# Quantised attention block followed by shared and top-4 routed experts

A Trainium2 kernel in raw Bass, and a series of changes to it. Each change is traced through the code, then its result is given.

The kernel runs five engine programs that are ordered only by counted semaphores, and it cuts nearly all of its on-chip buffers by hand from one tensor `mem`, so that later phases lie on the words of earlier ones. A first phase normalises the rows of `x`, projects keys and values in `GK` groups of four tiles, rounds them to 8 bits, splits the keys into bf16 parts and moves them with transposing DMAs from the sync engine. The `pairs` loops then compute attention and store the rows of `x1` and `xn2`, and the early functions finish these steps, choose the top experts and run the shared expert for `SHARED` tiles. The routed phase gathers listed rows into four `xg` buffers. It multiplies them with expert weights from a ring of `RING` slots and adds the scaled result `y[l]` to `out` by accumulating DMAs that alternate between the semaphores `added[0]` and `added[1]`.

## The inputs

The reference program's inputs, by name, type and shape:

~~~text
x: float32 [4, 512, 512]
ctx_2048: float32 [4, 512, 512]
L0_xattn_Wq: float32 [512, 512]
L0_xattn_bq: float32 [512]
L0_xattn_Wkv: float32 [512, 1024]
L0_xattn_bkv: float32 [1024]
L0_xattn_Wp: float32 [512, 512]
L0_xattn_bp: float32 [512]
L0_ffn_router_w: float32 [32, 512]
L0_ffn_expert_bias: float32 [32]
L0_ffn_gate_w: float32 [32, 256, 512]
L0_ffn_up_w: float32 [32, 256, 512]
L0_ffn_down_w: float32 [32, 512, 256]
L0_ffn_shared_gate_w: float32 [256, 512]
L0_ffn_shared_up_w: float32 [256, 512]
L0_ffn_shared_down_w: float32 [512, 256]
~~~

## The kernel

This version passes the check below. Parts that the changes do not touch are left out, as marked.

~~~python
import math
from contextlib import ExitStack
import concourse.bass as bass
from concourse import mybir
F32 = mybir.dt.float32
BF16 = mybir.dt.bfloat16
F16 = mybir.dt.float16
I32 = mybir.dt.int32
U32 = mybir.dt.uint32
I8 = mybir.dt.int8
U8 = mybir.dt.uint8
U16 = mybir.dt.uint16
ACT = mybir.ActivationFunctionType
ALU = mybir.AluOpType
AX = mybir.AxisListType
P = 128
ROUND = 1.5 * 2.0 ** 23
def attention_and_experts(nc, x, ctx_in, wq, wkv, wp, biases, bv, router, ebias, moe_w, out):
    T, D = x.shape
    TK = ctx_in.shape[0]
    DC = D // P
    HD = 32
    H = D // HD
    TT = T // P
    KT = TK // P
    GK = KT // DC
    E = router.shape[1] // DC
    I = D // 2
    TOP = 4
    EW = moe_w.shape[2]
    HALF = TK // 2
    LAG = 7
    BEHIND = 3
    OUT_AT = (9, 10, 11, 13, 14)
    NS = 4
    SURE = T * TOP // P
    RT = SURE + E
    NT = RT + 8
    RING = 8
    FREE_RING = 5
    SHARED = TT
    LIST_AT = (9, 10, 11, 12)
    AHEAD = 2
    SHARED_PIECES = 4
    SHARED_AT = (5, 6, 7, 8)
    QSCALE = 1.0 / math.sqrt(HD)
    LN255 = math.log(255.0)
    EPS = 1e-5
    PAIR = 2 * H
    xn2_dram = nc.dram_tensor("xn2_dram", (T, D + E), F32, kind="Internal").ap()
    xn_dram = nc.dram_tensor("xn_dram", (T, D), F32, kind="Internal").ap()
    with ExitStack() as es:
        def sb(name, shape, dt):
            return es.enter_context(nc.sbuf_tensor(name, shape, dt))
        psS = [es.enter_context(nc.psum_tensor(f"psS{c}", [P, HALF], F32)) for c in range(2)]
        psAV = [es.enter_context(nc.psum_tensor(f"psAV{c}", [P, D], F32)) for c in range(2)]
        psT = es.enter_context(nc.psum_tensor("psT", [P, D], F32))
        psP = es.enter_context(nc.psum_tensor("psP", [P, D], F32))
# ... lines 59 to 73 left out
        WORDS = 50900
        mem = sb("mem", [P, WORDS], F32)
        at = [0]
        def cut(words, dt=F32):
            a = mem[:, at[0]:at[0] + words]
            at[0] += words
            assert at[0] <= WORDS, at[0]
            return a if dt == F32 else a.bitcast(dt)
# ... lines 82 to 105 left out
        Z = [cut(H) for _ in range(2)]
        x1_stats = cut(8)
        x1_sum, x1_squares, minus_mean = x1_stats[:, 0:1], x1_stats[:, 1:2], x1_stats[:, 2:3]
        M = cut(2 * NS)
        NB = cut(NS)
        phase_start = at[0]
        ct = [cut(D) for _ in range(4)]
        cT = cut(DC * 4 * P).rearrange("p (c t) -> p c t", c=DC)
        vTb = mem[:, phase_start:phase_start + DC * TK // 2].bitcast(BF16).rearrange("p (c t) -> p c t", c=DC)
        bias_at = H * TK // 2
        bias_sb = mem[0:1, bias_at:bias_at + 3 * D]
        bias_rows = mem[0:1, bias_at + 3 * D:bias_at + 3 * 3 * D].bitcast(BF16)[:, 0:9 * D].rearrange(
            "p (r n) -> p r n", r=3)
        vT = cut(DC * TK).rearrange("p (c t) -> p c t", c=DC)
        vT8 = cut(DC * TK // 4, I8).rearrange("p (c t) -> p c t", c=DC)
        ks = [cut(D) for _ in range(2)]
        behind_keys = at[0]
        k8 = cut(D // 4, I8)
        kr = cut(D)
        kamax, ksc, krc = cut(H), cut(H), cut(H)
        kst = [cut(H * P // 2, BF16).rearrange("p (h j d) -> p h j d", h=H, j=4) for _ in range(2)]
        wkv_sb = cut(DC * 2 * D).rearrange("p (c n) -> p c n", c=DC)
        x_buf = (xt, xr, cut(D), logits[:].rearrange("p t e -> p (t e)"))
        qT0 = mem[:, at[0] - H * P // 2:at[0]].bitcast(BF16).rearrange("p (h q) -> p h q", h=H)
        assert H * P // 2 == 2 * D
        at[0] = phase_start
        pb = [cut(TK // 2, BF16).rearrange("p (j b q) -> p j b q", b=2, q=P) for _ in range(NS)]
        S = [cut(TK) for _ in range(NS)]
        an = cut(D)
        anT = cut(D).rearrange("p (c t) -> p c t", c=DC)
        x1 = cut(D)
        xn2 = cut(D)
        at[0] = behind_keys
        p8 = [cut(TK // 4, U8) for _ in range(NS)]
        pT = [cut(TK // 4, U16) for _ in range(NS)]
        xn2T = cut(D).rearrange("p (c t) -> p c t", c=DC)
        qT = [qT0, cut(H * P // 2, BF16).rearrange("p (h q) -> p h q", h=H)]
        assert at[0] <= WORDS - H * P // 2
        at[0] = 0
        MU = 4
        shared_w = cut(EW)
        xg = [cut(D + E) for _ in range(MU)]
        xT = [cut(D).rearrange("p (c t) -> p c t", c=DC) for _ in range(2)]
        gu = [cut(2 * I) for _ in range(2)]
        sg = [cut(I) for _ in range(2)]
        hid = [cut(I) for _ in range(2)]
        hT = [cut(I).rearrange("p (c t) -> p c t", c=I // P) for _ in range(2)]
        y_all = cut(MU * D)
        y = [y_all[:, l * D:(l + 1) * D] for l in range(MU)]
        assert at[0] <= 12 * TK // 2
        absl, ex, u, lnu, inv, score, sel, full, prod, share = (
            cut(TT * E).rearrange("p (t e) -> p t e", t=TT) for _ in range(10))
        onehot = [cut(TT * E).rearrange("p (t e) -> p t e", t=TT) for _ in range(TOP)]
# ... lines 159 to 169 left out
        ends_col = cut(1)
        passed_hot = cut(NT // 2, BF16)
        te_sb = cut(NT, I32)
        changes = cut(NT)
# ... lines 174 to 197 left out
        def bank_of(k):
            return psAV[0][:] if isinstance(k, int) and k <= AHEAD else bankT
# ... lines 200 to 205 left out
        def sem(name):
            return es.enter_context(nc.semaphore(name))
# ... lines 208 to 326 left out
        def due(value):
            return not isinstance(value, int) or value > 0
        def apart(eng, value):
            if not isinstance(value, int):
                eng.sem_inc(passed, 1)
        def there(t):
            return not isinstance(t, int) or 0 <= t < TT
        def within(n):
            return not isinstance(n, int) or 0 <= n < TT * H
        block = es.enter_context(nc.Block())
        def bc(ap, n):
            return ap.unsqueeze(2).to_broadcast([P, ap.shape[1], n])
        def hv(ap):
            return ap.rearrange("p (h d) -> p h d", h=H)
        def query_bank(t):
            return psS[1][:, D:2 * D] if isinstance(t, int) and t == 0 else psP[:]
# ... lines 343 to 404 left out
        def pe_step(pe, tt, l):
# ... lines 406 to 431 left out
            if within(n - 1):
                if isinstance(n, int) and n == 1:
                    for b in range(2):
                        pe.wait_ge(keys_moved[b], 16 * KT // 2)
                scores(1, n - 1, p if h else 1 - p, (h - 1) % H)
            if h == 2:
# ... lines 438 to 504 left out
        def dve_stats(dve, t, b):
            dve.wait_ge(x_in, 16 * (t + 1))
            if due(t):
                dve.wait_ge(ln_ag, t)
            nc.vector.bn_stats(bst, x_buf[b]).then_inc(ln_bn, 1)
        def dve_scale(dve, t):
            if not there(t):
                return
            dve.wait_ge(query_mm, t + 1)
            nc.vector.tensor_reduce(amax, hv(query_bank(t)), AX.X, ALU.max, apply_absolute_value=True).then_inc(q_amax, 1)
        def dve_whole(dve, t, p):
            if not there(t):
# ... lines 517 to 572 left out
        def pool_normal(pool, t, b):
            pool.wait_ge(ln_root[0], 3 * t + 3)
            apart(pool, t + 1)
            nc.gpsimd.tensor_scalar(x_buf[b], x_buf[b], rstd[0], shift[0], ALU.mult, ALU.add).then_inc(xn_ready, 1)
        def pool_scale(pool, t, p):
            pool.wait_ge(q_amax, t + 1)
            apart(pool, t + 1)
            nc.gpsimd.tensor_scalar(sq[p], amax, QSCALE / 127.0, 1e-8, ALU.mult, ALU.max).then_inc(q_scale, 1)
            pool.wait_ge(q_scale, t + 1)
            apart(pool, t + 1)
# ... lines 583 to 642 left out
        def rows(ap, t):
            return ap[t * P:(t + 1) * P, :] if isinstance(t, int) else ap[bass.ds(t * P, P), :]
# ... lines 645 to 698 left out
        def keyed(ap):
            return ap.rearrange("p (j q b) -> p j b q", b=2, q=P)
        def by_parity(ap):
            return ap.rearrange("p (j b q) -> p j b q", b=2, q=P)
        def pairs(eng, step):
            for l in range(PAIR):
                step(eng, 0, l)
            with eng.Fori(1, TT // 2 - 1) as tt:
                for l in range(PAIR):
                    step(eng, tt, l)
            for l in range(PAIR):
                step(eng, TT // 2 - 1, l)
        def pool_constants(pool):
# ... lines 712 to 718 left out
            pool.wait_ge(r_iota, 5)
            nc.gpsimd.tensor_copy(count[:], count_i[:]).then_inc(r_iota, 1)
            nc.gpsimd.tensor_copy(part[:], part_i[:]).then_inc(r_iota, 1)
            pool.wait_ge(r_iota, 7)
            nc.gpsimd.tensor_copy(count_h[:], count[:]).then_inc(r_iota, 1)
        def pe_tokens(pe, k, l):
            pe.wait_ge(own_in[l], 16 * (k // MU + 1))
# ... lines 726 to 733 left out
            last.then_inc(tokens_tr, 1)
        def pe_hidden(pe, k, o):
            pe.wait_ge(h_ready, k + 1)
            if due(k):
                pe.wait_ge(hT_ready, k)
            if isinstance(k, int) and k == 0:
                pe.wait_ge(q8_ready, TT)
                pe.wait_ge(logits_cp, TT - 2)
            if isinstance(k, int) and k == 1:
                pe.wait_ge(logits_cp, TT)
            for c in range(I // P):
                last = nc.tensor.transpose(bankH[:, c * P:(c + 1) * P], hid[o][:, c * P:(c + 1) * P], ident[:])
            last.then_inc(h_tr, 1)
        def pe_up(pe, k, o, w, seen=None, xo=None):
            pe.wait_ge(xT_ready, (k if seen is None else seen) + 1)
            if due(k - 1):
                pe.wait_ge(gu_ready, k - 1)
            for c in range(DC):
                last = nc.tensor.matmul(bankG[o], xT[o if xo is None else xo][:, c, :], w(c * 2 * I, 2 * I), start=(c == 0), stop=(c == DC - 1))
            last.then_inc(gu_mm, 1)
        def pe_down(pe, k, o, w):
            pe.wait_ge(hT_ready, k + 1)
            if due(k - 1):
                pe.wait_ge(y_ready, k - 1)
            for c in range(I // P):
                last = nc.tensor.matmul(bankY[o], hT[o][:, c, :], w(DC * 2 * I + c * D, D),
                                        start=(c == 0), stop=(c == I // P - 1))
            last.then_inc(down_mm, 1)
        def act_tokens(act, k, o):
            act.wait_ge(tokens_tr, k + 1)
            if due(k - 1):
                act.wait_ge(gu_mm, k - 1)
            nc.scalar.activation(xT[o].rearrange("p c t -> p (c t)"), bank_of(k), ACT.Copy).then_inc(xT_ready, 1)
        def act_hidden(act, k, o):
            act.wait_ge(h_tr, k + 1)
            if due(k - 1):
                act.wait_ge(down_mm, k - 1)
            nc.scalar.activation(hT[o].rearrange("p c t -> p (c t)"), bankH, ACT.Copy).then_inc(hT_ready, 1)
# ... lines 772 to 776 left out
        def dve_gate(dve, k, o):
            dve.wait_ge(gu_mm, k + 1)
            if due(k - 1):
                dve.wait_ge(silu_ready, k - 1)
            nc.vector.tensor_scalar(gu[o], bankG[o], 7.0, -7.0, ALU.min, ALU.max).then_inc(gu_ready, 1)
        def dve_hid(dve, k, o):
            dve.wait_ge(silu_ready, k + 1)
# ... lines 784 to 786 left out
        def shared_weights(at0, n):
            return shared_w[:, at0:at0 + n]
# ... lines 789 to 835 left out
        def pe_ends(pe):
            pe.wait_ge(r_ends, 1)
            nc.tensor.transpose(bankX[0:E, E:E + P], ends, ident[:]).then_inc(r_totals, 1)
        def pe_experts(pe):
            pe.wait_ge(r_ends, 2)
            nc.tensor.matmul(bankX[:, E + P:E + P + NT], onesb[0:E, :], passed_hot[0:E, :],
                             start=True, stop=True).then_inc(r_totals, 1)
# ... lines 843 to 887 left out
        def dve_early(dve):
            done = [0]
            def then(instruction):
                done[0] += 1
                instruction.then_inc(r_chain, 1)
                if due(done[0]):
                    dve.wait_ge(r_chain, done[0])
            v_ = nc.vector
            def gate(k):
                dve_gate(dve, k, k % 2)
            def hidden(k):
                dve_hid(dve, k, k % 2)
            def tokens(k):
                dve.wait_ge(tokens_tr, k + 1)
                nc.vector.tensor_copy(xT[k].rearrange("p c t -> p (c t)"), bank_of(k)).then_inc(xT_ready, 1)
            for l in range(PAIR):
                dve_step(dve, TT // 2, l)
# ... lines 905 to 915 left out
            dve.wait_ge(r_exp, 1)
            v_.tensor_scalar(u, ex, 1.0, None, ALU.add).then_inc(r_plus, 1)
            dve.wait_ge(r_plus, 1)
            then(v_.tensor_scalar(full, u, -1.0, None, ALU.add))
# ... lines 920 to 931 left out
            for t in range(TT):
                v_.max(top8[:, t, :], sel[:, t, :]).then_inc(s_top, 1)
            hidden(2)
            dve.wait_ge(s_top, TT)
# ... lines 936 to 999 left out
            for j in range(TOP):
# ... lines 1001 to 1005 left out
                if j == 0:
                    dve.wait_ge(r_totals, 2)
                    then(v_.tensor_copy(ends_col[0:E, :], bankX[0:E, E:E + 1]))
                    v_.tensor_scalar(passed_hot[0:E, :], count[0:E, 0:NT], ends_col[0:E, :], None, ALU.is_ge).then_inc(r_ends, 1)
            gate(12)
            hidden(12)
            dve.wait_ge(listed, TOP)
            then(v_.tensor_scalar(pad_of, bankL, 0.0, 2.0 * T, ALU.is_equal, ALU.mult))
            v_.scalar_tensor_tensor(rows_sb, bankL, -1.0, pad_of, ALU.add, ALU.add).then_inc(rows_ready, 1)
            then(v_.tensor_scalar(extraf, ends[:, E - 1:E], 0.5, -SURE / 2.0 + 0.25, ALU.mult, ALU.add))
            then(v_.tensor_scalar(extraf, extraf, ROUND, ROUND, ALU.add, ALU.subtract))
            then(v_.tensor_scalar(extraf, extraf, 0.0, None, ALU.max))
            v_.tensor_copy(extra_sb, extraf).then_inc(r_extra, 1)
            v_.tensor_copy(ends_i, ends).then_inc(r_extra, 1)
            gate(13)
            hidden(13)
            dve.wait_ge(r_totals, 3)
            then(v_.tensor_scalar(te_sb, bankX[:, E + P:E + P + NT], E - 1.0, None, ALU.min))
            then(v_.memset(changes[:, 0:1], 0.0))
            then(v_.tensor_tensor(changes[:, 1:NT], te_sb[:, 1:NT], te_sb[:, 0:NT - 1], ALU.not_equal))
            v_.tensor_scalar(after_changes, changes, 16.0, None, ALU.mult).then_inc(te_ready, 1)
            gate(14)
            hidden(14)
            gate(15)
            hidden(15)
        def load_expert(sp, e, s, piece):
            words = slice(piece * EW // 2, (piece + 1) * EW // 2)
            sp.dma_start(ring[:, s * EW + words.start:s * EW + words.stop], moe_w[e, :, words]).then_inc(expert_in[s], 16)
        def sp_early(sp):
            def tokens(k):
                sp.dma_start(xg[k % MU][:, 0:D], rows(xn2_dram, k)[:, 0:D]).then_inc(own_in[k % MU], 16)
            for l in range(PAIR):
                sp_step(sp, TT // 2, l)
                if l == 5:
                    for k in range(AHEAD):
                        sp.wait_ge(tokens_tr, k + 1)
                        tokens(k + MU)
            sp.wait_ge(x1_stored, 16 * TT)
            sp.wait_ge(xn2_stored, 16 * TT)
            sp.wait_ge(av_done, TT * H)
            sp.wait_ge(router_mm, TT)
            sp.wait_ge(logits_cp, TT)
            for k in range(AHEAD, SHARED):
                if k + MU < SHARED:
                    sp.wait_ge(tokens_tr, k + 1)
                    tokens(k + MU)
                if k < AHEAD + FREE_RING:
                    for piece in range(2):
                        load_expert(sp, k - AHEAD, k - AHEAD, piece)
                if k == 5:
                    sp.wait_ge(share_ready, 1)
                    sp.dma_start(xn2_dram[:, D:D + E].rearrange("(t p) e -> p t e", p=P), share).then_inc(share_stored, 16)
            for s in range(FREE_RING):
                sp.wait_ge(expert_in[s], 32)
                sp.sem_inc(expert_there, 1)
            sp.wait_ge(listed, TOP)
            for s in range(FREE_RING, RING):
                for piece in range(2):
                    load_expert(sp, s, s, piece)
        def sp_experts(sp):
            for s in range(FREE_RING, RING):
                sp.wait_ge(expert_in[s], 32)
                sp.sem_inc(expert_there, 1)
            sp.wait_ge(r_extra, 2)
            for e in range(RING, E):
                s = e % RING
                done = sp.value_load(ends_i[0:1, e - RING:e - RING + 1], min_val=0, max_val=RT) + SHARED
                sp.wait_ge(down_mm, done)
                apart(sp, done)
                load_expert(sp, e, s, 0)
                if e > RING:
                    sp.wait_ge(expert_in[(e - 1) % RING], 32 * ((e - 1) // RING + 1))
                    sp.sem_inc(expert_there, 1)
                sp.wait_ge(down_mm, done + 1)
                apart(sp, done)
                load_expert(sp, e, s, 1)
            sp.wait_ge(expert_in[(E - 1) % RING], 32 * ((E - 1) // RING + 1))
            sp.sem_inc(expert_there, 1)
        def sp_end(sp):
            extra = sp.value_load(extra_sb[0:1, 0:1], min_val=0, max_val=E // 2)
            end = extra * 2 + (SHARED + SURE)
            for j in range(2):
                sp.wait_ge(added[j], 16 * extra + 8 * SURE)
                apart(sp, end)
        FIRST = SHARED // MU
        BY_PE = MU - 1
        GROUPS = SURE // MU
        def column(ap, k):
            return ap[:, k:k + 1] if isinstance(k, int) else ap[:, bass.ds(k, 1)]
        def later(kk, l):
            return not isinstance(kk, int) or MU * kk + l > SHARED
        def routed(eng, step, tail):
# ... lines 1098 to 1110 left out
        def pool_gather(pool, l, list_column):
            nc.gpsimd.indirect_dma_start(out=xg[l], out_offset=None, in_=xn2_dram,
                                         in_offset=bass.IndirectOffsetOnAxis(list_column, 0),
                                         bounds_check=T - 1, oob_is_err=False).then_inc(tokens_in[l], 16)
        def pool_add(pool, out_rows, values, landed):
            nc.gpsimd.indirect_dma_start(out=out, out_offset=bass.IndirectOffsetOnAxis(out_rows, 0),
                                         in_=values, in_offset=None, compute_op=ALU.add,
                                         bounds_check=T - 1, oob_is_err=False).then_inc(landed, 16)
        def pool_gather_next(pool, kk, l):
            k = MU * kk + l
            pool.wait_ge(share_kept, k - SHARED + 1)
            apart(pool, k)
            if isinstance(kk, int):
                if k - SHARED < BY_PE:
                    pool.wait_ge(tokens_tr, k + 1)
                pool_gather(pool, l, rows_sb[:, k - SHARED + MU:k - SHARED + MU + 1])
            else:
                pool.wait_ge(next_rows_ready, k - SHARED - 2 * MU + 2)
                apart(pool, k)
                pool_gather(pool, l, next_rows[l])
        def turns(kk, l):
            return 2 * (kk - FIRST) + l // 2
        def pool_step_routed(pool, kk, l):
            k = MU * kk + l
            if not later(kk, l):
                pool.wait_ge(te_ready, 1)
            changed = pool.value_load(column(after_changes[0:1, :], k - SHARED), min_val=0, max_val=16)
            if isinstance(kk, int) and l < BY_PE - 1:
                for n in ((0, 1), (2,))[l]:
                    pool_gather_next(pool, kk, n)
            pool_gather_next(pool, kk + (l + BY_PE) // MU, (l + BY_PE) % MU)
            pool.wait_ge(y_ready, k + 1)
            apart(pool, k)
            own = l % 2
            pool.wait_ge(tile_rows_ready, k - SHARED + 1)
            apart(pool, k)
            if due(turns(kk, l)):
                pool.wait_ge(added[own], 16 * turns(kk, l))
                apart(pool, k)
            if isinstance(kk, int) and l in (1, 2):
                pool.wait_ge(added[1 - own], 16)
            elif later(kk, l):
                pool.wait_ge(added[1 - own], changed + 16 * (turns(kk, l) + own - 1))
                pool.sem_inc(passed, 1)
            pool_add(pool, tile_rows[l], y[l], added[own])
        def pool_tail(pool, end):
            for j in range(2):
                pool.wait_ge(added[j], 8 * (end - SHARED))
                apart(pool, end)
            for l in range(MU):
                pool.wait_ge(tokens_in[l], 16 * ((end - SHARED + MU + BY_PE + MU - 1 - l) // MU))
                apart(pool, end)
        def pool_early(pool):
            def add(k):
                pool.wait_ge(y_ready, k + 1)
                pool.wait_ge(x1_stored, 16 * (k + 1))
                pool_add(pool, own_rows[:, k:k + 1], y[k % 2], y_stored[k % 2])
            for l in range(PAIR):
# ... lines 1169 to 1181 left out
        def pool_routed(pool):
            for o in range(2):
                pool.wait_ge(y_stored[o], 16 * SHARED // 2)
            routed(pool, pool_step_routed, pool_tail)
        def expert_of(eng, k):
            return eng.value_load(column(te_sb[0:1, :], k - SHARED), min_val=0, max_val=E - 1)
        def weights_of(e):
            return lambda at0, n: ring[:, bass.ds((e % RING) * EW + at0, n)]
        def pe_gathered(pe, kk, l):
            pe.wait_ge(tokens_in[l], 16 * (kk - FIRST + 1))
            pe.wait_ge(xT_ready, MU * kk + l)
            for c in range(DC):
                last = nc.tensor.transpose(bankT[:, c * P:(c + 1) * P], xg[l][:, c * P:(c + 1) * P], ident[:])
            last.then_inc(tokens_tr, 1)
        def pe_up_around(pe, k, w, stationary, between):
            pe.wait_ge(xT_ready, k + 1)
            pe.wait_ge(gu_ready, k - 1)
            o = between[1]
            for c in range(DC):
                if c == DC // 2 and between[0]:
                    pe_hidden(pe, k - 1, 1 - o)
                last = nc.tensor.matmul(bankG[o], stationary[:, c, :], w(c * 2 * I, 2 * I), start=(c == 0), stop=(c == DC - 1))
            last.then_inc(gu_mm, 1)
        def pe_routed(pe, kk, l):
            k, o, b = MU * kk + l, l % 2, (l - 1) % 2
            by_pe = isinstance(kk, int) and l < BY_PE
            if not later(kk, l):
                pe.wait_ge(te_ready, 1)
            e = expert_of(pe, k)
            if later(kk, l):
                w_before = weights_of(expert_of(pe, k - 1))
            else:
                pe_gathered(pe, kk, l)
            if isinstance(kk, int) and l + 1 < BY_PE:
                pe_gathered(pe, kk, l + 1)
            pe.wait_ge(expert_there, e + 1)
            pe_up_around(pe, k, weights_of(e), xT[o] if by_pe else xT_routed[l], (later(kk, l), o))
            if later(kk, l):
                pe_down(pe, k - 1, b, w_before)
        def pe_end(pe, end):
            last_weights = weights_of(expert_of(pe, end - 1))
            pe_hidden(pe, end - 1, 1)
            pe_down(pe, end - 1, 1, last_weights)
        def act_place(act, kk, l, pieces):
            k, i = MU * kk + l, l % 2
            whole = xT_routed[l].rearrange("p c (t b) -> p c t b", t=4)
            for piece in pieces:
                if piece == 0:
                    act.wait_ge(turned, k - SHARED - BY_PE + 1)
                    if isinstance(kk, int) and k - SHARED < BY_PE + MU:
                        act.wait_ge(down_mm, SHARED)
                    else:
                        act.wait_ge(gu_mm, k - MU + 1)
                    nc.scalar.activation(xT_routed[l].rearrange("p c t -> p (c t)"),
                                         blocks[i].rearrange("p c t b -> p (c t b)"), ACT.Copy).then_inc(placed, 1)
                else:
                    g, j = (piece - 1) // 2, (piece - 1) % 2
                    to, of = slice(32 * (2 * g + j), 32 * (2 * g + j + 1)), slice(32 * (2 * g + 1 - j), 32 * (2 * g + 2 - j))
                    if piece == 1:
                        act.wait_ge(placed, 4 * (k - SHARED - BY_PE) + 1)
                    last = piece == 4
                    nc.scalar.activation(whole[to, :, 1 - j::2, :], blocks[i][of, :, j::2, :],
                                         ACT.Copy).then_inc(xT_ready if last else placed, 1)
        def act_routed(act, kk, l):
            k, o, b = MU * kk + l, l % 2, (l - 1) % 2
            n = (kk + (l + 2) // MU, (l + 2) % MU)
            if not later(kk, l):
                act_tokens(act, k, o)
            if isinstance(kk, int) and l + 1 < BY_PE:
                act_tokens(act, k + 1, b)
            if later(kk, l):
                act_hidden(act, k - 1, b)
            if later(kk, l):
                act_place(act, n[0], n[1], (0, 1))
            act_silu(act, k, o)
            if later(kk, l):
                act_place(act, n[0], n[1], (2, 3, 4))
        def act_end(act, end):
            act_hidden(act, end - 1, 1)
        def dve_routed_out(dve, kk, l):
            k, o = MU * kk + l, l % 2
            dve.wait_ge(down_mm, k + 1)
            if not isinstance(kk, int):
                dve.wait_ge(added[o], 16 * (turns(kk, l) - (l != MU - 1)))
            elif l < 2:
                dve.wait_ge(y_stored[o], 16 * SHARED // 2)
            nc.vector.tensor_scalar(y[l], bankY[o], kept[l], None, ALU.mult).then_inc(y_ready, 1)
        def dve_tile_rows(dve, kk, l):
            k = MU * kk + l
            if not isinstance(k, int):
                dve.wait_ge(added[l % 2], 16 * (turns(kk, l) - 1))
            nc.vector.tensor_copy(tile_rows[l], column(rows_sb, k - SHARED)).then_inc(tile_rows_ready, 1)
        def dve_turn(dve, kk, l, h):
            k, i = MU * kk + l, l % 2
            if h == 0:
                dve.wait_ge(tokens_in[l], 16 * (kk - FIRST + 1))
                if isinstance(kk, int) and k - SHARED < BY_PE + 2:
                    dve.wait_ge(down_mm, SHARED)
                else:
# ... lines 1281 to 1295 left out
        def dve_next_rows(dve, kk, l):
            k = MU * kk + l
            nc.vector.tensor_copy(next_rows[l], column(rows_sb, k - SHARED + MU)).then_inc(next_rows_ready, 1)
        def dve_routed(dve, kk, l):
            k, o, b = MU * kk + l, l % 2, (l - 1) % 2
            n = (kk + (l + BY_PE) // MU, (l + BY_PE) % MU)
            if not later(kk, l):
                dve.wait_ge(te_ready, 1)
                for first in range(BY_PE):
                    dve_keep(dve, kk, first)
# ... lines 1306 to 1316 left out
        def dve_end(dve, end):
# ... lines 1318 to 1321 left out
            dve.wait_ge(down_mm, end)
            dve.wait_ge(added[1], 8 * (end - SHARED) - 32)
            nc.vector.tensor_scalar(y_all[:, bass.ds(last * D, D)], bankY[1], share_last, None,
                                    ALU.mult).then_inc(y_ready, 1)
        @block.sync
        def _(sp):
# ... lines 1328 to 1342 left out
            def move_biases(j, moved):
                for r in range(3):
                    sp.dma_start(bias3[r:r + 1, j * D:(j + 1) * D], bias_rows[:, r, j * D:(j + 1) * D]).then_inc(moved, 16)
# ... lines 1346 to 1363 left out
            def normals(g, last=False):
                for r in range(4):
# ... lines 1366 to 1370 left out
                    if not (last and r == 3):
                        sp.dma_start(x_buf[(r + 1) % 4], rows(x, i + 1)).then_inc(x_in, 16)
            def move_keys(g, r):
                i = 4 * g + r
                sp.wait_ge(k_low, i + 1)
                apart(sp, i + 1)
                dst = kT[:, :, bass.ds(i * P, P)] if not isinstance(i, int) else kT[:, :, i * P:(i + 1) * P]
                sp.dma_start_transpose(dst, kst[r % 2].rearrange("p h j d -> p (h j d)")).then_inc(keys_moved[r % 2], 16)
            def keys(g, prefetch):
                for r in range(4):
                    if prefetch:
                        load_context(g + 1, r)
                    if r >= 1:
                        move_keys(g, r - 1)
                move_keys(g, 3)
            normals(0)
            sp.dma_start(xn, rows(xn_dram, 0)).then_inc(xn_in, 16)
            keys(0, True)
            with sp.Fori(1, GK - 2) as g:
                normals(g)
                keys(g, True)
            normals(GK - 2)
            keys(GK - 2, False)
            normals(GK - 1, True)
            store_normal(TT - 1, 3)
            sp.wait_ge(query_tr, 1)
            sp.wait_ge(xn_stored, 16 * TT)
            sp.dma_start(xn, rows(xn_dram, 1)).then_inc(xn_in, 16)
            sp.wait_ge(q_spread, 1)
            sp.wait_ge(v_mm, KT)
            sp.dma_start_transpose(qT[0], qst.rearrange("p h j d -> p (h j d)")).then_inc(queries_moved[0], 16)
            def move_values(m):
                sp.wait_ge(v_whole, m + 1)
                sp.dma_start_transpose(v[:, :, m * P:(m + 1) * P], vTb[:, m, :]).then_inc(v_moved, 16)
            for r in range(4):
                move_keys(GK - 1, r)
            for m in range(DC):
                move_values(m)
            pairs(sp, sp_step)
            sp_early(sp)
            sp_experts(sp)
            sp_end(sp)
        @block.gpsimd
        def _(pool):
            nc.gpsimd.memset(ident[:], 0.0).then_inc(constants_ready, 1)
            nc.gpsimd.memset(neghalf[:], -0.5).then_inc(constants_ready, 1)
            nc.gpsimd.memset(qst[:, :, 3, :], 0.0).then_inc(spread_zero, 1)
            nc.gpsimd.memset(ones3[:], 1.0).then_inc(constants_ready, 1)
            for b in range(2):
                nc.gpsimd.memset(kst[b][:, :, 3, :], 0.0).then_inc(constants_ready, 1)
            pool.wait_ge(constants_ready, 5)
            nc.gpsimd.affine_select(out=ident[:], in_=ident[:], compare_op=ALU.not_equal, fill=1.0, base=0,
                                        pattern=[[-1, P]], channel_multiplier=1).then_inc(constants_ready, 1)
# ... lines 1424 to 1426 left out
            def normal(t, b):
                pool_root(pool, 0, t)
                pool_normal(pool, t, b)
            for r in range(4):
                normal(r, r)
            pool.wait_ge(spread_zero, 1)
            pool_scale(pool, 0, 0)
            pool_spread(pool, 0)
            with pool.Fori(1, GK) as g:
                for r in range(4):
                    normal(4 * g + r, r)
            pool.wait_ge(c_tr, KT)
            for m in range(DC):
                pool.wait_ge(v8_ready, m + 1)
                if m == 2:
                    pool.wait_ge(k_low, KT)
                nc.gpsimd.tensor_scalar(by_parity(vTb[:, m, :]), keyed(vT8[:, m, :]),
                                            1.0, 0.0, ALU.mult, ALU.add).then_inc(v_whole, 1)
            pool.wait_ge(w_p, 32)
            pool.wait_ge(v8_ready, DC)
            pairs(pool, pool_step)
            pool_early(pool)
            pool_routed(pool)
        @block.scalar
        def _(act):
            def context(g, r):
                i = 4 * g + r
                act.wait_ge(c_tr, i + 1)
                if due(i - 3):
                    act.wait_ge(k_mm, i - 3)
                nc.scalar.activation(cT[:, :, r * P:(r + 1) * P],
                                         psT[:].rearrange("p (c t) -> p c t", c=DC), ACT.Copy).then_inc(c_ev, 1)
            def evacuate_values(g):
                for m in range(DC):
                    act.wait_ge(v_mm, 4 * g + m + 1)
                    if m == 0:
                        act.wait_ge(w_kv, 32)
                    dst = vT[:, m, bass.ds(g * D, D)] if not isinstance(g, int) else vT[:, m, g * D:(g + 1) * D]
                    nc.scalar.activation(dst, psS[m % 2][:, 0:D], ACT.Identity, bias=bvT[:, m:m + 1]).then_inc(v_ev, 1)
            def high(g, r):
                i = 4 * g + r
                act.wait_ge(k_ready, i + 1)
                if due(16 * (2 * g + r // 2)):
                    act.wait_ge(keys_moved[r % 2], 16 * (2 * g + r // 2))
                act.wait_ge(constants_ready, 5)
                nc.scalar.activation(kst[r % 2][:, :, 0, :], hv(ks[r % 2]), ACT.Copy).then_inc(k_high, 1)
            def middle(g, r):
                act.wait_ge(k_rest, 4 * g + r + 1)
                nc.scalar.activation(kst[r % 2][:, :, 1, :], hv(kr), ACT.Copy).then_inc(k_mid, 1)
            def whole_values(m):
                act.wait_ge(v_recip, m + 1)
                nc.scalar.activation(vT8[:, m, :], vT[:, m, :], ACT.Identity, scale=rv[:, m:m + 1]).then_inc(v8_ready, 1)
            def keys(g, first=False, last=False):
                evacuate_values(g)
                if last:
                    for m in range(DC):
                        whole_values(m)
                for r in range(4):
                    if not last:
                        context(g + 1, r)
                    if r >= 1:
                        middle(g, r - 1)
                    if first and r == 3:
                        act.wait_ge(query_tr, 1)
                        nc.scalar.activation(xnT.rearrange("p c t -> p (c t)"), psT[:], ACT.Copy).then_inc(query_ev, 1)
                    high(g, r)
                middle(g, 3)
            for r in range(4):
                context(0, r)
            keys(0, first=True)
            with act.Fori(1, GK - 1) as g:
                keys(g)
            keys(GK - 1, last=True)
            pairs(act, act_step)
            act_early(act)
            routed(act, act_routed, act_end)
        @block.vector
        def _(dve):
            def rest(g, r):
                dve.wait_ge(k_high, 4 * g + r + 1)
                if due(4 * g + r):
                    dve.wait_ge(k_low, 4 * g + r)
                nc.vector.tensor_tensor(hv(kr), hv(ks[r % 2]), kst[r % 2][:, :, 0, :], ALU.subtract).then_inc(k_rest, 1)
            def low(g, r):
                dve.wait_ge(k_mid, 4 * g + r + 1)
                nc.vector.tensor_tensor(kst[r % 2][:, :, 2, :], hv(kr), kst[r % 2][:, :, 1, :],
                                            ALU.subtract).then_inc(k_low, 1)
            def keys(g):
                last = isinstance(g, int) and g == GK - 1
                first = isinstance(g, int) and g == 0
                for m in range(DC):
                    dve.wait_ge(v_ev, 4 * g + m + 1)
                    part = vT[:, m, bass.ds(g * D, D)] if not isinstance(g, int) else vT[:, m, g * D:(g + 1) * D]
                    nc.vector.tensor_reduce((svm if first else vmax)[:, m:m + 1], part, AX.X, ALU.max,
                                                apply_absolute_value=True).then_inc(v_amax, 1)
                    if last:
                        values(m)
                    dve_stats(dve, 4 * g + m, m)
                    dve_mean(dve, 4 * g + m)
                if not last:
                    dve.wait_ge(v_amax, 4 * g + DC)
                    if not first:
                        nc.vector.tensor_tensor(svm, svm, vmax, ALU.max).then_inc(v_top, 1)
                        dve.wait_ge(v_top, g)
                for r in range(4):
                    i = 4 * g + r
                    ps = bankK[r]
                    dve.wait_ge(k_mm, i + 1)
                    nc.vector.tensor_reduce(kamax, hv(ps), AX.X, ALU.max, apply_absolute_value=True).then_inc(k_amax, 1)
                    dve.wait_ge(k_amax, i + 1)
                    nc.vector.tensor_scalar(ksc, kamax, 1.0 / 127.0, 1e-8, ALU.mult, ALU.max).then_inc(k_scale, 1)
                    dve.wait_ge(k_scale, i + 1)
                    nc.vector.reciprocal(krc, ksc).then_inc(k_recip, 1)
                    if r >= 1:
                        rest(g, r - 1)
                    dve.wait_ge(k_recip, i + 1)
                    nc.vector.tensor_tensor(hv(k8), hv(ps), bc(krc, HD), ALU.mult).then_inc(k_whole, 1)
                    dve.wait_ge(k_whole, i + 1)
                    nc.vector.tensor_tensor(hv(ks[r % 2]), hv(k8), bc(ksc, HD), ALU.mult).then_inc(k_ready, 1)
                    if r >= 1:
                        low(g, r - 1)
                rest(g, 3)
                low(g, 3)
            def values(m):
                col = slice(m, m + 1)
                dve.wait_ge(v_amax, KT + m - DC + 1)
                nc.vector.tensor_tensor(svm[:, col], svm[:, col], vmax[:, col], ALU.max).then_inc(v_top, 1)
                dve.wait_ge(v_top, GK - 2 + m + 1)
                nc.vector.tensor_scalar(sv[:, col], svm[:, col], 1.0 / 127.0, 1e-8, ALU.mult, ALU.max).then_inc(v_scale, 1)
                dve.wait_ge(v_scale, m + 1)
                nc.vector.reciprocal(rv[:, col], sv[:, col]).then_inc(v_recip, 1)
# ... lines 1558 to 1580 left out
        def _(pe):
# ... lines 1582 to 1590 left out
            def project_keys(g, r):
# ... lines 1592 to 1598 left out
                if isinstance(i, int) and i == 0:
                    pe.wait_ge(key_bias_moved, 48)
                nc.tensor.matmul(ps, ones3[:], bias3[:, D:2 * D], start=False, stop=True).then_inc(k_mm, 1)
            def keys(g, last=False):
                pe.wait_ge(c_ev, 4 * g + 4)
                if isinstance(g, int) and g == 0:
                    pe.wait_ge(w_kv, 32)
                for m in range(DC):
                    if due(4 * g + m - 1):
                        pe.wait_ge(v_ev, 4 * g + m - 1)
                    for c in range(DC):
                        value = nc.tensor.matmul(psS[m % 2][:, 0:D], wkv_sb[:, c, D + m * P:D + (m + 1) * P],
                                                 cT[:, c, :], start=(c == 0), stop=(c == DC - 1))
                    value.then_inc(v_mm, 1)
                if isinstance(g, int) and g == 0:
                    pe.wait_ge(w_k, 16)
                for r in range(4):
                    project_keys(g, r)
                    if not last:
                        transpose_context(g + 1, r)
# ... lines 1619 to 1629 left out
            keys(GK - 1, last=True)
            pe.wait_ge(k_whole, KT)
            pe.wait_ge(v_ev, 4 * GK)
            for b in range(2):
                pe.wait_ge(keys_moved[b], 16 * KT // 4)
            pairs(pe, pe_step)
            pe_early(pe)
            routed(pe, pe_routed, pe_end)
def _chunks(a):
    import numpy as np
    return np.ascontiguousarray(a.reshape(-1, P, a.shape[-1]).transpose(1, 0, 2).reshape(P, -1))
def kernel(**inputs):
# ... lines 1642 to 1646 left out
    D = x.shape[-1]
    def expert(gate, up, down):
        return np.concatenate([_chunks(np.concatenate([gate.T, up.T], axis=1)), _chunks(down.T)], axis=1)
# ... lines 1650 to 1666 left out
    for name, array in arrays.items():
        array = np.ascontiguousarray(array)
        fed[f"in_{name}"] = array
        aps[name] = nc.dram_tensor(f"in_{name}", array.shape, mybir.dt.from_np(array.dtype), kind="ExternalInput").ap()
    out = nc.dram_tensor("out_y", (x.size // D, D), F32, kind="ExternalOutput").ap()
# ... lines 1672 to 1675 left out
~~~

## The check

Each version is built for the chip and then run in the instruction-level simulator with its race detector on. The run must end, and the outputs must be finite and agree with the reference within bounds. A version can fail by a data race (a PSUM bank conflict among them), a semaphore race, a deadlock, NaN or inf, wrong values, a read of memory that it has not written, or a refusal by the build. The simulator fills memory that was never written with NaN and refuses most reads of bytes that still belong to an earlier tile.

## Change 1, to the kernel above

~~~diff
--- before.py
+++ after.py
@@ -118,6 +118,7 @@
             "p (r n) -> p r n", r=3)
         vT = cut(DC * TK).rearrange("p (c t) -> p c t", c=DC)
         vT8 = cut(DC * TK // 4, I8).rearrange("p (c t) -> p c t", c=DC)
+        qT0 = mem[:, at[0]:at[0] + H * P // 2].bitcast(BF16).rearrange("p (h q) -> p h q", h=H)
         ks = [cut(D) for _ in range(2)]
         behind_keys = at[0]
         k8 = cut(D // 4, I8)
@@ -126,8 +127,6 @@
         kst = [cut(H * P // 2, BF16).rearrange("p (h j d) -> p h j d", h=H, j=4) for _ in range(2)]
         wkv_sb = cut(DC * 2 * D).rearrange("p (c n) -> p c n", c=DC)
         x_buf = (xt, xr, cut(D), logits[:].rearrange("p t e -> p (t e)"))
-        qT0 = mem[:, at[0] - H * P // 2:at[0]].bitcast(BF16).rearrange("p (h q) -> p h q", h=H)
-        assert H * P // 2 == 2 * D
         at[0] = phase_start
         pb = [cut(TK // 2, BF16).rearrange("p (j b q) -> p j b q", b=2, q=P) for _ in range(NS)]
         S = [cut(TK) for _ in range(NS)]
~~~

The change places `qT0` on the words of the two `ks` buffers instead of the last `H * P // 2` words cut for the key phase. Two things are to be checked: whether every access to `ks` in the last key group is over before the transpose into `qT[0]`, which waits for `q_spread` and `v_mm`, writes there, and whether those words stay clear of `S`, `xn2` and `p8` afterwards.

`qT0` now starts where the two `ks` buffers start and covers both, `H * P // 2` = 2 * 512 words. In the last key group the tensor engine issues its value matmuls, each group ending in `value.then_inc(v_mm, 1)`, before it calls `project_keys`. So `v_mm` reaches 16 before `k_mm` reaches 13. Only after `k_mm` 13 does the vector engine write `ks[0]` for this group, and `high` and `rest(g, 0)` read it later still.

`pool_spread(pool, 0)` is issued before Pool's loop over groups 1 to 3, so `q_spread` proves nothing about the last group. On the sync engine the last `move_keys` ahead of the transpose waits for `k_low` 12, and the `move_keys(GK - 1, r)` calls stand behind it. Nothing orders the transpose after the read of `ks[0]` in `rest`, so query bytes can replace keys still in use.

The later overlays are clear: `ct`, `cT`, `vT` and `vT8` take 14336 words, as do `pb`, `S` and the four row buffers through `xn2`, and `p8` starts at `behind_keys`. The write into `ks` is a data race.

Verdict: it fails with a data race.

Result: the version failed with a data race.

~~~text
RaceCondition: Single-core race (core 0)
WRITE(mem) without proper synchronization with prior op READ(mem) which is DVE instruction #173, but this WRITE is only synchronized with DVE instructions through #164. The current op is SDMA packets on HWDGE queue of SP (qSPDynamicHW) engines 0,1,2,3,4,5,6,7,8,9,10,11,12,13,14,15 (#79 on engine 0).
Prior Instruction I-4820 : DVE TensorTensor wait:S[k_low]>=12 out=[dt.float32@mem_set+43600:[[50900, 128], [1, 512]]] in=[dt.float32@mem_set+42448:[[50900, 128], [1, 512]], dt.bfloat16@mem_set+88320:[[101800, 128], [128, 16], [1, 32]]] op=AluOpType.subtract  update:S[k_rest]++1
[cut]
~~~

## Change 2, to the kernel above

~~~diff
--- before.py
+++ after.py
@@ -118,6 +118,7 @@
             "p (r n) -> p r n", r=3)
         vT = cut(DC * TK).rearrange("p (c t) -> p c t", c=DC)
         vT8 = cut(DC * TK // 4, I8).rearrange("p (c t) -> p c t", c=DC)
+        qT0 = mem[:, at[0]:at[0] + H * P // 2].bitcast(BF16).rearrange("p (h q) -> p h q", h=H)
         ks = [cut(D) for _ in range(2)]
         behind_keys = at[0]
         k8 = cut(D // 4, I8)
@@ -126,8 +127,6 @@
         kst = [cut(H * P // 2, BF16).rearrange("p (h j d) -> p h j d", h=H, j=4) for _ in range(2)]
         wkv_sb = cut(DC * 2 * D).rearrange("p (c n) -> p c n", c=DC)
         x_buf = (xt, xr, cut(D), logits[:].rearrange("p t e -> p (t e)"))
-        qT0 = mem[:, at[0] - H * P // 2:at[0]].bitcast(BF16).rearrange("p (h q) -> p h q", h=H)
-        assert H * P // 2 == 2 * D
         at[0] = phase_start
         pb = [cut(TK // 2, BF16).rearrange("p (j b q) -> p j b q", b=2, q=P) for _ in range(NS)]
         S = [cut(TK) for _ in range(NS)]
@@ -140,7 +139,6 @@
         pT = [cut(TK // 4, U16) for _ in range(NS)]
         xn2T = cut(D).rearrange("p (c t) -> p c t", c=DC)
         qT = [qT0, cut(H * P // 2, BF16).rearrange("p (h q) -> p h q", h=H)]
-        assert at[0] <= WORDS - H * P // 2
         at[0] = 0
         MU = 4
         shared_w = cut(EW)
@@ -1023,7 +1021,8 @@
             then(v_.tensor_scalar(te_sb, bankX[:, E + P:E + P + NT], E - 1.0, None, ALU.min))
             then(v_.memset(changes[:, 0:1], 0.0))
             then(v_.tensor_tensor(changes[:, 1:NT], te_sb[:, 1:NT], te_sb[:, 0:NT - 1], ALU.not_equal))
-            v_.tensor_scalar(after_changes, changes, 16.0, None, ALU.mult).then_inc(te_ready, 1)
+            then(v_.scalar_tensor_tensor(changes, count[:, 0:NT], 8.0, changes, ALU.mult, ALU.mult))
+            v_.tensor_scalar(after_changes, changes, 1.0, None, ALU.max).then_inc(te_ready, 1)
             gate(14)
             hidden(14)
             gate(15)
@@ -1134,7 +1133,7 @@
             k = MU * kk + l
             if not later(kk, l):
                 pool.wait_ge(te_ready, 1)
-            changed = pool.value_load(column(after_changes[0:1, :], k - SHARED), min_val=0, max_val=16)
+            changed = pool.value_load(column(after_changes[0:1, :], k - SHARED), min_val=0, max_val=8 * NT)
             if isinstance(kk, int) and l < BY_PE - 1:
                 for n in ((0, 1), (2,))[l]:
                     pool_gather_next(pool, kk, n)
@@ -1147,10 +1146,8 @@
             if due(turns(kk, l)):
                 pool.wait_ge(added[own], 16 * turns(kk, l))
                 apart(pool, k)
-            if isinstance(kk, int) and l in (1, 2):
-                pool.wait_ge(added[1 - own], 16)
-            elif later(kk, l):
-                pool.wait_ge(added[1 - own], changed + 16 * (turns(kk, l) + own - 1))
+            if later(kk, l):
+                pool.wait_ge(added[1 - own], changed + 8 * own)
                 pool.sem_inc(passed, 1)
             pool_add(pool, tile_rows[l], y[l], added[own])
         def pool_tail(pool, end):
@@ -1262,7 +1259,7 @@
             k, o = MU * kk + l, l % 2
             dve.wait_ge(down_mm, k + 1)
             if not isinstance(kk, int):
-                dve.wait_ge(added[o], 16 * (turns(kk, l) - (l != MU - 1)))
+                dve.wait_ge(added[o], 16 * (turns(kk, l) - 1) + (l == MU - 1))
             elif l < 2:
                 dve.wait_ge(y_stored[o], 16 * SHARED // 2)
             nc.vector.tensor_scalar(y[l], bankY[o], kept[l], None, ALU.mult).then_inc(y_ready, 1)
@@ -1396,16 +1393,15 @@
             sp.wait_ge(query_tr, 1)
             sp.wait_ge(xn_stored, 16 * TT)
             sp.dma_start(xn, rows(xn_dram, 1)).then_inc(xn_in, 16)
+            for r in range(3):
+                move_keys(GK - 1, r)
             sp.wait_ge(q_spread, 1)
-            sp.wait_ge(v_mm, KT)
+            sp.wait_ge(k_low, KT)
             sp.dma_start_transpose(qT[0], qst.rearrange("p h j d -> p (h j d)")).then_inc(queries_moved[0], 16)
-            def move_values(m):
+            move_keys(GK - 1, 3)
+            for m in range(DC):
                 sp.wait_ge(v_whole, m + 1)
                 sp.dma_start_transpose(v[:, :, m * P:(m + 1) * P], vTb[:, m, :]).then_inc(v_moved, 16)
-            for r in range(4):
-                move_keys(GK - 1, r)
-            for m in range(DC):
-                move_values(m)
             pairs(sp, sp_step)
             sp_early(sp)
             sp_experts(sp)
@@ -1439,7 +1435,7 @@
             for m in range(DC):
                 pool.wait_ge(v8_ready, m + 1)
                 if m == 2:
-                    pool.wait_ge(k_low, KT)
+                    pool.wait_ge(k_mm, KT)
                 nc.gpsimd.tensor_scalar(by_parity(vTb[:, m, :]), keyed(vT8[:, m, :]),
                                             1.0, 0.0, ALU.mult, ALU.add).then_inc(v_whole, 1)
             pool.wait_ge(w_p, 32)
@@ -1478,12 +1474,11 @@
                 nc.scalar.activation(vT8[:, m, :], vT[:, m, :], ACT.Identity, scale=rv[:, m:m + 1]).then_inc(v8_ready, 1)
             def keys(g, first=False, last=False):
                 evacuate_values(g)
-                if last:
-                    for m in range(DC):
-                        whole_values(m)
                 for r in range(4):
                     if not last:
                         context(g + 1, r)
+                    else:
+                        whole_values(r)
                     if r >= 1:
                         middle(g, r - 1)
                     if first and r == 3:
~~~

The change puts `qT0` over `ks`, reorders the last key group's transposes and waits, and stores counts in `after_changes` for new waits on `added`. Two things are to be checked: whether the counts awaited in `pool_step_routed` and `dve_routed_out` are reachable and order overlapping adds and overwrites of `y[l]`, and whether `k_low` at `KT` is reachable and follows the last access to `ks`.

`after_changes` holds 8n for a tile n with a new expert and, through `ALU.max`, 1 otherwise. Each add raises its semaphore by 16. Before an odd tile stand (n + 1) / 2 adds on `added[0]`, before an even one n / 2 on `added[1]`, so `changed + 8 * own` is exactly full for a new expert. For a kept expert it is 9 or 1. When tile 1 keeps expert 0, Pool waits for 9 while only tile 0's add is out on `added[0]`.

The Trainium skill, "DMA: Bandwidth & Descriptors", states that only the full 16 shows that all data landed; 9 can be met part-way, a semaphore race. A chip would not be harmed: the `added[own]` waits leave only tile n - 1's add in flight, which a kept expert may overlap. `dve_routed_out` also waits one above a multiple of 16, but `added[1]` first rises through tile 1's add, issued after Pool's wait.

`high(3, 3)` needs `keys_moved[1]` at 112, the seventh odd move, issued before the `k_low` wait. `low(3, 3)` follows the last `rest` and `high`, so that place holds.

Verdict: it fails with a semaphore race.

Result: the version failed with a semaphore race.

~~~text
SemaphoreRace: Pool (I-2697) waits for semaphore $224 added_0 >= 9, which can be met part-way through Pool (I-2673) (incremented it to 16): on hardware the wait may pass before all of it has landed.
~~~

## Change 3, to the kernel above

~~~diff
--- before.py
+++ after.py
@@ -118,6 +118,7 @@
             "p (r n) -> p r n", r=3)
         vT = cut(DC * TK).rearrange("p (c t) -> p c t", c=DC)
         vT8 = cut(DC * TK // 4, I8).rearrange("p (c t) -> p c t", c=DC)
+        qT0 = mem[:, at[0]:at[0] + H * P // 2].bitcast(BF16).rearrange("p (h q) -> p h q", h=H)
         ks = [cut(D) for _ in range(2)]
         behind_keys = at[0]
         k8 = cut(D // 4, I8)
@@ -126,8 +127,6 @@
         kst = [cut(H * P // 2, BF16).rearrange("p (h j d) -> p h j d", h=H, j=4) for _ in range(2)]
         wkv_sb = cut(DC * 2 * D).rearrange("p (c n) -> p c n", c=DC)
         x_buf = (xt, xr, cut(D), logits[:].rearrange("p t e -> p (t e)"))
-        qT0 = mem[:, at[0] - H * P // 2:at[0]].bitcast(BF16).rearrange("p (h q) -> p h q", h=H)
-        assert H * P // 2 == 2 * D
         at[0] = phase_start
         pb = [cut(TK // 2, BF16).rearrange("p (j b q) -> p j b q", b=2, q=P) for _ in range(NS)]
         S = [cut(TK) for _ in range(NS)]
@@ -140,7 +139,6 @@
         pT = [cut(TK // 4, U16) for _ in range(NS)]
         xn2T = cut(D).rearrange("p (c t) -> p c t", c=DC)
         qT = [qT0, cut(H * P // 2, BF16).rearrange("p (h q) -> p h q", h=H)]
-        assert at[0] <= WORDS - H * P // 2
         at[0] = 0
         MU = 4
         shared_w = cut(EW)
@@ -1134,7 +1132,7 @@
             k = MU * kk + l
             if not later(kk, l):
                 pool.wait_ge(te_ready, 1)
-            changed = pool.value_load(column(after_changes[0:1, :], k - SHARED), min_val=0, max_val=16)
+            changed = pool.value_load(column(after_changes[0:1, :], k - SHARED), min_val=0, max_val=8 * NT)
             if isinstance(kk, int) and l < BY_PE - 1:
                 for n in ((0, 1), (2,))[l]:
                     pool_gather_next(pool, kk, n)
@@ -1396,16 +1394,15 @@
             sp.wait_ge(query_tr, 1)
             sp.wait_ge(xn_stored, 16 * TT)
             sp.dma_start(xn, rows(xn_dram, 1)).then_inc(xn_in, 16)
+            for r in range(3):
+                move_keys(GK - 1, r)
             sp.wait_ge(q_spread, 1)
-            sp.wait_ge(v_mm, KT)
+            sp.wait_ge(k_low, KT)
             sp.dma_start_transpose(qT[0], qst.rearrange("p h j d -> p (h j d)")).then_inc(queries_moved[0], 16)
-            def move_values(m):
+            move_keys(GK - 1, 3)
+            for m in range(DC):
                 sp.wait_ge(v_whole, m + 1)
                 sp.dma_start_transpose(v[:, :, m * P:(m + 1) * P], vTb[:, m, :]).then_inc(v_moved, 16)
-            for r in range(4):
-                move_keys(GK - 1, r)
-            for m in range(DC):
-                move_values(m)
             pairs(sp, sp_step)
             sp_early(sp)
             sp_experts(sp)
@@ -1439,7 +1436,7 @@
             for m in range(DC):
                 pool.wait_ge(v8_ready, m + 1)
                 if m == 2:
-                    pool.wait_ge(k_low, KT)
+                    pool.wait_ge(k_mm, KT)
                 nc.gpsimd.tensor_scalar(by_parity(vTb[:, m, :]), keyed(vT8[:, m, :]),
                                             1.0, 0.0, ALU.mult, ALU.add).then_inc(v_whole, 1)
             pool.wait_ge(w_p, 32)
@@ -1478,12 +1475,11 @@
                 nc.scalar.activation(vT8[:, m, :], vT[:, m, :], ACT.Identity, scale=rv[:, m:m + 1]).then_inc(v8_ready, 1)
             def keys(g, first=False, last=False):
                 evacuate_values(g)
-                if last:
-                    for m in range(DC):
-                        whole_values(m)
                 for r in range(4):
                     if not last:
                         context(g + 1, r)
+                    else:
+                        whole_values(r)
                     if r >= 1:
                         middle(g, r - 1)
                     if first and r == 3:
~~~

The change puts `qT0` over `ks`, moves three key transposes ahead of the query transpose, interleaves `whole_values`, relaxes a Pool wait to `k_mm`, and widens a load bound. Two things are to be checked: whether `k_low` at `KT` follows every access to `ks`, and whether no step needed to reach that count waits on `keys_moved` for a transpose that the sync engine issues only later.

`ks` is written under `k_ready` and read by `high` under `k_high` and by `rest` under `k_rest`, one increment per tile. `low(3, 3)` gives the sixteenth `k_low`. It waits for `k_mid` 16, `middle(3, 3)` for `k_rest` 16, `rest(3, 3)` for `k_high` 16 and `high(3, 3)` for `k_ready` 16. So `k_low` at `KT` = 16 follows every access to `ks`.

After group 2 each `keys_moved` stands at 96, which `high(3, 0)` and `high(3, 1)` want. `high(3, 2)` and `high(3, 3)` want 112, given by `move_keys(GK - 1, 0)` and `move_keys(GK - 1, 1)`, both ahead of the `k_low` wait. These need `k_low` 13 and 14, hence `middle(3, 0)` and `middle(3, 1)`, which the scalar engine issues before `high(3, 2)`. The third move needs `middle(3, 2)`, issued before `high(3, 3)`. Nothing on the way to 16 needs the fourth.

`whole_values(r)` waits on `v_recip`, given before the vector engine's loop over r. `k_mm` at `KT` comes from the last key projection, issued behind every value matmul, so no read of `cT` is left when Pool writes `vTb[:, 2, :]` over it. The words of `ks` lie between `xn2`, which ends 14336 words past `phase_start`, and `p8`. The values 0 and 16 lie within `8 * NT`.

Verdict: it passes the check.

Result: the version passed the check.

## Change 4, on top of change 3

~~~diff
--- before.py
+++ after.py
@@ -1021,7 +1021,8 @@
             then(v_.tensor_scalar(te_sb, bankX[:, E + P:E + P + NT], E - 1.0, None, ALU.min))
             then(v_.memset(changes[:, 0:1], 0.0))
             then(v_.tensor_tensor(changes[:, 1:NT], te_sb[:, 1:NT], te_sb[:, 0:NT - 1], ALU.not_equal))
-            v_.tensor_scalar(after_changes, changes, 16.0, None, ALU.mult).then_inc(te_ready, 1)
+            then(v_.scalar_tensor_tensor(changes, count[:, 0:NT], 8.0, changes, ALU.mult, ALU.mult))
+            v_.tensor_scalar(after_changes, changes, 1.0, None, ALU.max).then_inc(te_ready, 1)
             gate(14)
             hidden(14)
             gate(15)
@@ -1260,7 +1261,7 @@
             k, o = MU * kk + l, l % 2
             dve.wait_ge(down_mm, k + 1)
             if not isinstance(kk, int):
-                dve.wait_ge(added[o], 16 * (turns(kk, l) - (l != MU - 1)))
+                dve.wait_ge(added[o], 16 * (turns(kk, l) - 1) + (l == MU - 1))
             elif l < 2:
                 dve.wait_ge(y_stored[o], 16 * SHARED // 2)
             nc.vector.tensor_scalar(y[l], bankY[o], kept[l], None, ALU.mult).then_inc(y_ready, 1)
~~~

The change fills `after_changes` with eight times the tile's count where the expert changes and one elsewhere, and lowers the last lane's wait in `dve_routed_out`. Two things are to be checked: whether the adds issued before each wait in `pool_step_routed` can bring `added[1 - own]` to `changed + 16 * (turns(kk, l) + own - 1)`, and whether `y[l]` is overwritten only after its earlier add has landed.

Let n = `k - SHARED`; then `turns(kk, l)` is n // 2. For a new expert `changed` is now 8n, so an odd n waits for 16n - 8 while the other semaphore can hold 8n + 8: 40 against 32 at n = 3. An even n waits for 16n - 16 against 8n: 48 against 32 at n = 4. Pool issues the adds itself, so such a wait would never end. A kept expert waits for one above a multiple of 16.

Pool does not get there first. Tiles 1 and 2 wait for a plain 16, and at n = 3 `pool.wait_ge(y_ready, k + 1)` stands ahead, which needs the vector engine's output of lane 3. `dve_end` writes the last output itself, so each step writes its predecessor's, and lane 3 of group `FIRST` is written with a register `kk`. There `turns` is 1, and the wait is for 1 on `added[1]`.

Tile 1's add is the first on `added[1]` and raises it to 16, so 1 can be met part-way: a semaphore race. The earlier add from `y[l]` is covered by `16 * (turns(kk, l) - 1)`, so at this line only the simulator's rule is broken.

Verdict: it fails with a semaphore race.

Result: the version failed with a semaphore race.

~~~text
SemaphoreRace: DVE (I-6159) waits for semaphore $225 added_1 >= 1, which can be met part-way through Pool (I-2697) (incremented it to 16): on hardware the wait may pass before all of it has landed.
~~~

## Change 5, on top of change 3

~~~diff
--- before.py
+++ after.py
@@ -1132,7 +1132,7 @@
             k = MU * kk + l
             if not later(kk, l):
                 pool.wait_ge(te_ready, 1)
-            changed = pool.value_load(column(after_changes[0:1, :], k - SHARED), min_val=0, max_val=8 * NT)
+            changed = pool.value_load(column(after_changes[0:1, :], k - SHARED), min_val=0, max_val=16)
             if isinstance(kk, int) and l < BY_PE - 1:
                 for n in ((0, 1), (2,))[l]:
                     pool_gather_next(pool, kk, n)
@@ -1260,7 +1260,7 @@
             k, o = MU * kk + l, l % 2
             dve.wait_ge(down_mm, k + 1)
             if not isinstance(kk, int):
-                dve.wait_ge(added[o], 16 * (turns(kk, l) - (l != MU - 1)))
+                dve.wait_ge(added[o], 16 * (turns(kk, l) - 1) + (l == MU - 1))
             elif l < 2:
                 dve.wait_ge(y_stored[o], 16 * SHARED // 2)
             nc.vector.tensor_scalar(y[l], bankY[o], kept[l], None, ALU.mult).then_inc(y_ready, 1)
~~~

The change restores the bound of 16 on the `after_changes` load and lowers the last lane's wait on `added` in `dve_routed_out` to one above `16 * (turns(kk, l) - 1)`. Two things are to be checked: whether that count proves that the add which last read `y[l]` has landed, with another add possibly in flight on the semaphore, and whether every value in `after_changes` lies within the bound.

`pool_add` raises `added[own]` by 16, and Pool waits for `16 * turns(kk, l)` before its next add there, so one add at a time is in flight on each semaphore. Lanes 1 and 3 share `added[1]`, two adds per group. For lane 3 of group `kk` the first `turns(kk, l) - 1` adds end with lane 3 of the group before, the last reader of `y[3]`. The next add, lane 1 of group `kk`, takes the count from `16 * (turns(kk, l) - 1)` to `16 * turns(kk, l)`.

The new wait asks for one above the lower of these. The Trainium skill, "DMA: Bandwidth & Descriptors", states that sixteen engines each post their own +1 and that an intermediate value does not tell which bytes have landed. The vector engine's wait can pass part-way through lane 1's add, in group `FIRST` at a count of 1. That is a semaphore race. A chip would not be harmed, because the add that read `y[3]` is complete by then; the simulator's rule is what breaks.

`after_changes` is `changes`, 0 or 1, times 16.0, so the bound of 16 holds.

Verdict: it fails with a semaphore race.

Result: the version failed with a semaphore race.

~~~text
SemaphoreRace: DVE (I-6157) waits for semaphore $225 added_1 >= 1, which can be met part-way through Pool (I-2697) (incremented it to 16): on hardware the wait may pass before all of it has landed.
~~~

## Change 6, to the kernel above

~~~diff
--- before.py
+++ after.py
@@ -1439,7 +1439,7 @@
             for m in range(DC):
                 pool.wait_ge(v8_ready, m + 1)
                 if m == 2:
-                    pool.wait_ge(k_low, KT)
+                    pool.wait_ge(k_mm, KT)
                 nc.gpsimd.tensor_scalar(by_parity(vTb[:, m, :]), keyed(vT8[:, m, :]),
                                             1.0, 0.0, ALU.mult, ALU.add).then_inc(v_whole, 1)
             pool.wait_ge(w_p, 32)
@@ -1478,12 +1478,11 @@
                 nc.scalar.activation(vT8[:, m, :], vT[:, m, :], ACT.Identity, scale=rv[:, m:m + 1]).then_inc(v8_ready, 1)
             def keys(g, first=False, last=False):
                 evacuate_values(g)
-                if last:
-                    for m in range(DC):
-                        whole_values(m)
                 for r in range(4):
                     if not last:
                         context(g + 1, r)
+                    else:
+                        whole_values(r)
                     if r >= 1:
                         middle(g, r - 1)
                     if first and r == 3:
~~~

The change makes Pool wait for `k_mm` instead of `k_low` before writing `vTb[:, 2, :]`, and interleaves `whole_values` with the last group's key steps on the scalar engine. Two things are to be checked: whether `k_mm` at `KT` covers the last reader of every word that this write and the next overlay, and whether the new order leaves no cycle among `v_recip`, `k_mid`, `k_high` and `keys_moved`.

`vTb` starts at `phase_start` and gives each m `TK // 2` = 1024 words, so m = 0 and 1 lie on `ct` and m = 2 and 3 on `cT`, 2048 words each. `cT` is read by the value matmuls and the key projections. `k_mm` is raised by the matmul with `start=False, stop=True` that closes each of the sixteen projections, and the last one is issued behind every value matmul. The Trainium skill, "TensorE: Matmul & The Clock Gate", states that matmuls start and complete in program order, so 16 covers all readers of `cT`. The last `context` write precedes them through `c_ev` 16, and `c_tr` at `KT` covers `ct`.

The vector engine runs `values(m)` before its loop over r, and among other counts it needs `v_ev`, which `evacuate_values` gives first. Before the change the scalar engine waited for the same `v_recip` counts ahead of `high(3, 0)`, so every one of them arrives. `high(3, 2)` needs `keys_moved[0]` at 112, thus `move_keys(GK - 1, 0)`, `k_low` 13 and `middle(3, 0)`, which the scalar engine issues earlier. `high(3, 3)` needs `k_low` 14 and `middle(3, 1)`, issued before `high(3, 2)`. Every wait points back to earlier work, and no cycle closes.

Verdict: it passes the check.

Result: the version passed the check.

## Change 7, on top of change 3

~~~diff
--- before.py
+++ after.py
@@ -1132,7 +1132,7 @@
             k = MU * kk + l
             if not later(kk, l):
                 pool.wait_ge(te_ready, 1)
-            changed = pool.value_load(column(after_changes[0:1, :], k - SHARED), min_val=0, max_val=8 * NT)
+            changed = pool.value_load(column(after_changes[0:1, :], k - SHARED), min_val=0, max_val=16)
             if isinstance(kk, int) and l < BY_PE - 1:
                 for n in ((0, 1), (2,))[l]:
                     pool_gather_next(pool, kk, n)
@@ -1210,10 +1210,11 @@
                 w_before = weights_of(expert_of(pe, k - 1))
             else:
                 pe_gathered(pe, kk, l)
-            if isinstance(kk, int) and l + 1 < BY_PE:
-                pe_gathered(pe, kk, l + 1)
+            pe_gathered(pe, kk + (l + 1) // MU, (l + 1) % MU)
+            if later(kk, l):
+                pe_hidden(pe, k - 1, b)
             pe.wait_ge(expert_there, e + 1)
-            pe_up_around(pe, k, weights_of(e), xT[o] if by_pe else xT_routed[l], (later(kk, l), o))
+            pe_up(pe, k, o, weights_of(e))
             if later(kk, l):
                 pe_down(pe, k - 1, b, w_before)
         def pe_end(pe, end):
~~~

The change makes `pe_routed` call `pe_gathered` for the next tile at every step, run `pe_hidden` before the up projection, and use `pe_up` on `xT[o]`; it also restores a load bound of 16. Two things are to be checked: whether `xT[o]` holds tile `k`'s transposed tokens whenever `pe_up` reads it, and whether each added transpose has its `xg[l]` filled and `bankT` free.

`act_routed` is unchanged: it calls `act_tokens` for tile 16 and, while `l + 1 < BY_PE`, for tiles 17 and 18, which leaves tile 17 in `xT[1]` and tile 18 in `xT[0]`. From tile 19 on, `act_place` fills `xT_routed[l]` and still raises `xT_ready`. So `pe_up` for tile 19 passes its wait and multiplies tile 17's tokens, which gives wrong values.

Step l = 2 of group `FIRST` = 4 now calls `pe_gathered` for lane 3. It waits for `tokens_in[3]` at 16 and `xT_ready` at 19. The latter shows that `act_tokens` has emptied `bankT` for tile 18, so the bank is free. But Pool's step l = 0 already calls `pool_gather_next(pool, kk, 3)`, whose gather refills `xg[3]` and takes `tokens_in[3]` to 32. It waits for `share_kept` 4; the wait on `tokens_tr` applies only below `BY_PE` = 3.

Nothing therefore holds the refill behind the added transposes, which can read the next rows or a mixture. This data race on `xg[3]` is met first, since step l = 2 precedes the `pe_up` of tile 19.

Verdict: it fails with a data race.

Result: the version failed with a data race.

~~~text
RaceCondition: Single-core race (core 0)
READ(mem) without proper synchronization with prior op WRITE(mem) that updates tokens_in_3 to 32, but this READ only waited on tokens_in_3 >= 16. The prior op is SDMA packets on SWDGE queue 0 (qPoolDynamic) engines 0,1,2,3,4,5,6,7,8,9,10,11,12,13,14,15 (#22 on engine 0).
Prior Instruction I-2668 :  PL DMACopy out=[dt.float32@mem_set+4704:[[50900, 128], [1, 544]]] in=[dt.float32@xn2_dram_set:[[544, 2048], [1, 544]], dt.int32@mem_set+19454:[[50900, 128], [1, 1]], R[Pool_val_2047_2666]] queue=qPoolDynamic mode=Copy oob_is_err=False cce_op=AluOpType.bypass single_packet=False ant_dge_precooked=False  update:S[tokens_in_3]+=16
[cut]
~~~
